# Edge transpose and edge counts merged into one bf16 matmul, with the hypergraph product and the W2 transposes moved to other PSUM banks

A Trainium2 kernel in raw Bass, reviewed for correctness before it was run.

## The reference

~~~python
import numpy as np
import jax
import jax.numpy as jnp
def _softmax(x, axis=-1):
    return jax.nn.softmax(x, axis=axis)
def _gelu(x):
    return jax.nn.gelu(x, approximate=True)
def _silu(x):
    return jax.nn.silu(x)
def _sigmoid(x):
    return jax.nn.sigmoid(x)
def _layernorm(x, axis=-1, eps=1e-05):
    m = jnp.mean(x, axis=axis, keepdims=True)
    v = jnp.var(x, axis=axis, keepdims=True)
    return (x - m) / jnp.sqrt(v + eps)
def _scatter_add(tgt, idx, src, axis=0):
    return tgt.at[idx].add(src)
def _segment_sum(src, seg, n):
    return jax.ops.segment_sum(src, seg, n)
kernel_name = 'mk_adj_resnorm_d2_adj_r2_251bb5'
def setup_inputs(seed: int=0):
    np.random.seed(seed)
    _w = jnp.asarray
    def _rec_inputs():
        import jax
        import jax.numpy as jnp
        _gk = jax.random.key(seed)
        x = -0.0003929 + 0.9999 * jax.random.normal(jax.random.fold_in(_gk, 1), (64, 128, 256), jnp.float32)
        _a = jax.random.bernoulli(jax.random.fold_in(_gk, 2), 0.03125, (64, 128, 128))
        _a = jnp.logical_or(_a, jnp.eye(128, dtype=bool))
        _af = _a.astype(jnp.float32)
        _af = _af * jax.random.uniform(jax.random.fold_in(_gk, 3), (64, 128, 128), jnp.float32, 0.05, 1)
        adj = _af
        return (x, adj)
    x, adj = _rec_inputs()
    def _L0_gnn_setup():
        import jax, jax.numpy as jnp
        import numpy as np
        EPS = 1e-06
        key = jax.random.key(seed)
        k1, k2, k3 = jax.random.split(key, 3)
        B, N, F, O = (8, 2048, 256, 256)
        x = jax.random.normal(k1, (B, N, F), dtype=jnp.float32)
        adj = jax.random.uniform(k2, (B, N, N), dtype=jnp.float32)
        W = jax.random.normal(k3, (O, 2 * F), dtype=jnp.float32) * (1.0 / np.sqrt(2 * F))
        return {'x': x, 'adj': adj, 'W': W}
    _L0_gnn_all = _L0_gnn_setup()
    _L0_gnn_in = {k: v for k, v in _L0_gnn_all.items() if k in ('W',)}
    del _L0_gnn_all
    def _L1_gnn_setup():
        import jax, jax.numpy as jnp
        import numpy as np
        EPS_LN = 1e-05
        def hypergraph_conv(x, adj, W, b):
            N, C, _ = adj.shape
            H = (adj != 0).astype(x.dtype)
            w = adj.reshape(N, -1)[:, :C]
            xw = jnp.einsum('ncd,hd->nch', x, W)
            Dn = jnp.einsum('nce,ne->nc', H, w)
            Dn = jnp.where(Dn > 0, 1.0 / Dn, 0.0)
            Be = H.sum(axis=1)
            Be = jnp.where(Be > 0, 1.0 / Be, 0.0)
            m = Be[:, :, None] * jnp.einsum('nce,nch->neh', H, xw)
            out = Dn[:, :, None] * jnp.einsum('nce,neh->nch', H, m)
            return out + b
        def layer_norm(x, g, b):
            mu = jnp.mean(x, axis=-1, keepdims=True)
            var = jnp.var(x, axis=-1, keepdims=True)
            return (x - mu) * jax.lax.rsqrt(var + EPS_LN) * g + b
        key = jax.random.key(seed)
        ks = jax.random.split(key, 4)
        N, C, Din, Dh, Dout = (16, 512, 256, 512, 256)
        x = jax.random.normal(ks[0], (N, C, Din), dtype=jnp.float32)
        adj = jax.random.uniform(ks[1], (N, C, C), dtype=jnp.float32, minval=0.1, maxval=1.0)
        W1 = jax.random.normal(ks[2], (Dh, Din), dtype=jnp.float32) * (1.0 / np.sqrt(Din))
        b1 = jnp.zeros((Dh,), dtype=jnp.float32)
        gamma = jnp.ones((Dh,), dtype=jnp.float32)
        beta = jnp.zeros((Dh,), dtype=jnp.float32)
        W2 = jax.random.normal(ks[3], (Dout, Dh), dtype=jnp.float32) * (1.0 / np.sqrt(Dh))
        b2 = jnp.zeros((Dout,), dtype=jnp.float32)
        return {'x': x, 'adj': adj, 'W1': W1, 'b1': b1, 'gamma': gamma, 'beta': beta, 'W2': W2, 'b2': b2}
    _L1_gnn_all = _L1_gnn_setup()
    _L1_gnn_in = {k: v for k, v in _L1_gnn_all.items() if k in ('W1', 'b1', 'gamma', 'beta', 'W2', 'b2')}
    del _L1_gnn_all
    return {'x': x, 'adj': adj, 'L0_gnn_W': _L0_gnn_in['W'], 'L1_gnn_W1': _L1_gnn_in['W1'], 'L1_gnn_b1': _L1_gnn_in['b1'], 'L1_gnn_gamma': _L1_gnn_in['gamma'], 'L1_gnn_beta': _L1_gnn_in['beta'], 'L1_gnn_W2': _L1_gnn_in['W2'], 'L1_gnn_b2': _L1_gnn_in['b2']}
def reference(x, adj, L0_gnn_W, L1_gnn_W1, L1_gnn_b1, L1_gnn_gamma, L1_gnn_beta, L1_gnn_W2, L1_gnn_b2):
    import jax
    import jax.numpy as jnp
    def _L0_gnn_ref(x, adj, W):
        import jax, jax.numpy as jnp
        import numpy as np
        EPS = 1e-06
        deg = jnp.sum(adj, axis=-1, keepdims=True)
        agg = jnp.einsum('bij,bjf->bif', adj, x) / jnp.maximum(deg, EPS)
        cat = jnp.concatenate([x, agg], axis=2)
        out = jnp.einsum('bnf,of->bno', cat, W)
        return jax.nn.relu(out)
    def _L1_gnn_ref(x, adj, W1, b1, gamma, beta, W2, b2):
        import jax, jax.numpy as jnp
        import numpy as np
        EPS_LN = 1e-05
        def hypergraph_conv(x, adj, W, b):
            N, C, _ = adj.shape
            H = (adj != 0).astype(x.dtype)
            w = adj.reshape(N, -1)[:, :C]
            xw = jnp.einsum('ncd,hd->nch', x, W)
            Dn = jnp.einsum('nce,ne->nc', H, w)
            Dn = jnp.where(Dn > 0, 1.0 / Dn, 0.0)
            Be = H.sum(axis=1)
            Be = jnp.where(Be > 0, 1.0 / Be, 0.0)
            m = Be[:, :, None] * jnp.einsum('nce,nch->neh', H, xw)
            out = Dn[:, :, None] * jnp.einsum('nce,neh->nch', H, m)
            return out + b
        def layer_norm(x, g, b):
            mu = jnp.mean(x, axis=-1, keepdims=True)
            var = jnp.var(x, axis=-1, keepdims=True)
            return (x - mu) * jax.lax.rsqrt(var + EPS_LN) * g + b
        h = jax.nn.relu(hypergraph_conv(x, adj, W1, b1))
        h = layer_norm(h, gamma, beta)
        y = hypergraph_conv(h, adj, W2, b2)
        return y + x
    x = _layernorm(x + _L0_gnn_ref(x, adj, L0_gnn_W), axis=-1)
    x = _layernorm(x + _L1_gnn_ref(x, adj, L1_gnn_W1, L1_gnn_b1, L1_gnn_gamma, L1_gnn_beta, L1_gnn_W2, L1_gnn_b2), axis=-1)
    return x
_drawn_inputs = setup_inputs
def setup_inputs(seed=0):
    import zlib
    import numpy as np
    out = dict(_drawn_inputs(seed))
    spreads = {'L1_gnn_b1': (0.0, 0.1),
     'L1_gnn_gamma': (1.0, 0.2),
     'L1_gnn_beta': (0.0, 0.1),
     'L1_gnn_b2': (0.0, 0.1)}
    factors = {}
    for name, (base, spread) in spreads.items():
        noise = np.random.default_rng([zlib.crc32(name.encode()), seed]).standard_normal(out[name].shape)
        drawn = base * np.exp(spread * noise) if base else spread * noise
        out[name] = jnp.asarray(drawn.astype(out[name].dtype))
    for name, factor in factors.items():
        out[name] = (out[name] * factor).astype(out[name].dtype)
    return out
~~~

## The kernel before

This version passed the check below.

~~~python
import concourse.bass as bass
from concourse import mybir
from contextlib import ExitStack
def gnn_hypergraph_kernel(nc: bass.Bass, x: bass.AP, adj: bass.AP, gnn_w: bass.AP, w1: bass.AP,
                          b1: bass.AP, gamma: bass.AP, beta: bass.AP, w2: bass.AP, b2: bass.AP,
                          out: bass.AP):
    fp32 = mybir.dt.float32
    fp32r = mybir.dt.float32r
    bf16 = mybir.dt.bfloat16
    ALU = mybir.AluOpType
    ACT = mybir.ActivationFunctionType
    AX = mybir.AxisListType
    GRAPHS, P, D = x.shape
    HID = w1.shape[0]
    KD = D // P
    KH = HID // P
    PAIRS = GRAPHS // 2
    EPS_DEG = 1e-6
    EPS_LN = 1e-5
    TINY = 1.17549435e-38
    STAT = D + 2
    x_d = x.rearrange("(n g) p d -> n p g d", g=2)
    adj_d = adj.rearrange("(n g) p e -> n p g e", g=2)
    out_d = out.rearrange("(n g) p d -> n p g d", g=2)
    ctx = ExitStack()
    with ctx:
        def sb(name, shape, dt=fp32):
            return ctx.enter_context(nc.sbuf_tensor(name, shape, dt))
        def sem(name):
            return ctx.enter_context(nc.semaphore(name))
        ident = sb("ident", [P, P])
        ident_bf = sb("ident_bf", [P, P], bf16)
        ones_col = sb("ones_col", [P, 2])
        ones_bf = sb("ones_bf", [P, 2], bf16)
        hid_mean = sb("hid_mean", [P, P])
        minus_half = sb("minus_half", [P, 2])
        floors = sb("floors", [P, 4])
        w0_raw = sb("w0_raw", [P, D // P, 2 * D])
        w1_raw = sb("w1_raw", [P, KH, D])
        w2_raw = sb("w2_raw", [P, D // P, HID])
        wab = [sb(f"wab_{part}", [P, KD, 2 * D], fp32r) for part in ("high", "low")]
        w1t = [sb(f"w1t_{part}", [P, KD, HID], fp32r) for part in ("high", "low")]
        w2t = sb("w2t", [P, KH, D])
        w2g = sb("w2g", [P, KH, D + 2])
        w2c = [sb(f"w2c_{part}", [P, KH, D + 2], fp32r) for part in ("high", "low")]
        b1_col = sb("b1_col", [P, KH])
        gamma_col = sb("gamma_col", [P, KH])
        beta_col = sb("beta_col", [P, KH])
        beta_wide = sb("beta_wide", [P, KH, P])
        b2_rows = sb("b2_rows", [P, D])
        b2_half = sb("b2_half", [P, D])
        beta_w2 = sb("beta_w2", [P, D])
        x_sb = sb("x_sb", [P, 2, 2, D])
        adj_sb = sb("adj_sb", [P, 2, 2, P])
        hub_sb = sb("hub_sb", [P, 2, 2, P])
        sums = sb("sums", [P, 4])
        safe = sb("safe", [P, 4])
        recips = sb("recips", [P, 4])
        dn = sb("dn", [P, 2])
        picked = sb("picked", [P, 2, P])
        edges = sb("edges", [P, 2, P], bf16)
        adj_n = sb("adj_n", [P, 2, P])
        edges_dn = sb("edges_dn", [P, 2, P])
        adj_t = sb("adj_t", [P, 2, 2, P])
        edges_dn_t = sb("edges_dn_t", [P, 2, P])
        counts = sb("counts", [P, 2])
        be = sb("be", [P, 2])
        edges_be_t = sb("edges_be_t", [P, 2, P])
        g_sb = sb("g_sb", [P, 2, 2, P])
        x_t = [sb(f"x_t_{part}", [P, 2, KD, P], fp32r) for part in ("high", "low")]
        yb_sb = sb("yb_sb", [P, 2, D])
        pre1 = sb("pre1", [P, 2, D])
        stats1 = sb("stats1", [P, 2, 6])
        mv1 = sb("mv1", [P, 2, 2])
        veps1 = sb("veps1", [P, 2])
        rstd1 = sb("rstd1", [P, 2])
        x1 = sb("x1", [P, 2, D])
        x1_b2 = sb("x1_b2", [P, 2, 2, D])
        u_t = [sb(f"u_t_{part}", [P, KD, 2, P], fp32r) for part in ("high", "low")]
        h = sb("h", [P, KH, 2, P])
        h_split = [sb(f"h_{part}", [P, KH, 2, P], fp32r) for part in ("high", "low")]
        h_sq = sb("h_sq", [P, KH, 2, P])
        h_sq2 = sb("h_sq2", [P, KH // 2, 2, P])
        h_sq1 = sb("h_sq1", [P, 2, P])
        hsum = sb("hsum", [P, 2, 2])
        mean_sq = sb("mean_sq", [P, 2])
        var_h = sb("var_h", [P, 2])
        veps_h = sb("veps_h", [P, 2])
        rstd_h = sb("rstd_h", [P, 2])
        q_sb = sb("q_sb", [P, 2, D])
        pre2 = sb("pre2", [P, 2, 2, D])
        stats2 = sb("stats2", [P, 2, 6])
        mv2 = sb("mv2", [P, 2, 2])
        veps2 = sb("veps2", [P, 2])
        rstd2 = sb("rstd2", [P, 2, 2])
        shift2 = sb("shift2", [P, 2, 2])
        out_sb = sb("out_sb", [P, 2, 2, D])
        bank = [ctx.enter_context(nc.psum_tensor(f"bank{i}", [P, 512], fp32)) for i in range(8)]
        ps_adj_t = bank[0][:, 0:2 * P]
        ps_edn_t = bank[0][:, 2 * P:4 * P]
        ps_edges_t = bank[1][:, 0:P].bitcast(bf16)
        ps_counts = bank[1][:, P:P + 2]
        ps_g = bank[1][:, 2 * P:4 * P]
        ps_x_t = bank[2]
        ps_y = [bank[3], bank[4]]
        ps_u_t = bank[5]
        ps_f = bank[2]
        ps_z = [bank[6], bank[7]]
        ps_q = [bank[6], bank[7]]
        s_w_in = [sem(f"w{i}_in") for i in range(3)]
        s_vectors_in = sem("vectors_in")
        s_consts = sem("consts")
        s_rows = sem("rows_ready")
        s_w_ps = [sem(f"w{i}_turned") for i in range(3)]
        s_w_hi = [sem(f"w{i}_high_ready") for i in range(3)]
        s_w_lo = [sem(f"w{i}_low_ready") for i in range(3)]
        s_w2t = sem("w2t_ready")
        s_w2g = sem("w2g_ready")
        s_beta_ps = sem("beta_in_psum")
        s_mean_ps = sem("mean_in_psum")
        s_beta_w2 = sem("beta_w2_ready")
        s_centred = sem("w2_centred")
        s_x_in = [sem(f"x_in{i}") for i in range(2)]
        s_adj_in = [sem(f"adj_in{i}") for i in range(2)]
        s_stored = [sem(f"stored{i}") for i in range(2)]
        s_sums = sem("sums_ready")
        s_safe = sem("safe_ready")
        s_recips = sem("recips_ready")
        s_dn = sem("dn_ready")
        s_prep = sem("prep_ready")
        s_adj_ps = sem("adj_transposed")
        s_adj_t = sem("adj_t_ready")
        s_edn_t = sem("edges_dn_t_ready")
        s_counts = sem("counts_ready")
        s_be = sem("be_ready")
        s_ebe_t = sem("edges_be_t_ready")
        s_g_ps = sem("g_in_psum")
        s_g = sem("g_ready")
        s_x_ps = sem("x_transposed")
        s_x_hi = sem("x_t_high_ready")
        s_x_t = sem("x_t_ready")
        s_y_ps = sem("y_in_psum")
        s_yb = sem("yb_ready")
        s_p_ps = sem("p_in_psum")
        s_pre1 = sem("pre1_ready")
        s_stats1 = sem("stats1_ready")
        s_mv1 = sem("mv1_ready")
        s_veps1 = sem("veps1_ready")
        s_rstd1 = sem("rstd1_ready")
        s_x1 = sem("x1_ready")
        s_x1_b2 = sem("x1_b2_ready")
        s_u_ps = sem("u_in_psum")
        s_u_hi = sem("u_t_high_ready")
        s_u_t = sem("u_t_ready")
        s_z_ps = sem("z_in_psum")
        s_h = sem("h_ready")
        s_h_hi = sem("h_high_ready")
        s_h_lo = sem("h_low_ready")
        s_h_sq = sem("h_sq_ready")
        s_h_sq2 = sem("h_sq2_ready")
        s_h_sq1 = sem("h_sq1_ready")
        s_q_ps = sem("q_in_psum")
        s_hsum = sem("hsum_ready")
        s_mean_sq = sem("mean_sq_ready")
        s_var_h = sem("var_h_ready")
        s_veps_h = sem("veps_h_ready")
        s_rstd_h = sem("rstd_h_ready")
        s_q = sem("q_ready")
        s_f_ps = sem("f_in_psum")
        s_pre2 = sem("pre2_ready")
        s_stats2 = sem("stats2_ready")
        s_mv2 = sem("mv2_ready")
        s_veps2 = sem("veps2_ready")
        s_rstd2 = sem("rstd2_ready")
        s_shift2 = sem("shift2_ready")
        s_out = sem("out_ready")
        HIGH, LOW = 0, 1
        PASSES = ((HIGH, HIGH), (HIGH, LOW), (LOW, HIGH))
        H_FIRST = [(HIGH, 0), (HIGH, 1), (LOW, 0), (LOW, 1), (HIGH, 2), (HIGH, 3)]
        H_LAST = [(LOW, 2), (LOW, 3)]
        def nth(i, c, per=1, k=0):
            return 2 * per * i + (per * c + k + 1)
        def loads(i, c):
            return 16 * i + 16 * (c // 2 + 1)
        def run(eng, step):
            for t in range(4):
                step(0, t)
            with eng.Fori(2, PAIRS // 2 - 2) as i:
                step(i, 0)
                step(i, 1)
            for t in range(PAIRS - 4, PAIRS + 3):
                step(0, t)
        def is_step(i, c, t):
            return isinstance(i, int) and c == t
        def live(i, c):
            return not isinstance(i, int) or 0 <= c < PAIRS
        def later(i, c, least):
            return not isinstance(i, int) or c >= least
        block = ctx.enter_context(nc.Block())
        @block.sync
        def _(sp):
            def load_adj(i, c):
                slot = c % 2
                if later(i, c, 2):
                    sp.wait_ge(s_prep, nth(i, c - 2, 3, 2))
                sp.dma_start(adj_sb[:, slot], adj_d[2 * i + c]).then_inc(s_adj_in[slot], 16)
                for g in range(2):
                    row = adj_d[2 * i + c, 0:1, g, :].to_broadcast([P, P])
                    sp.dma_start(hub_sb[:, slot, g], row).then_inc(s_adj_in[slot], 16)
            def load_x(i, c):
                slot = c % 2
                if later(i, c, 2):
                    sp.wait_ge(s_pre1, nth(i, c - 2, 2, 1))
                sp.dma_start(x_sb[:, slot], x_d[2 * i + c]).then_inc(s_x_in[slot], 16)
            load_x(0, 0)
            sp.dma_start(w0_raw[:, :, :], gnn_w.rearrange("(b p) f -> p b f", p=P)).then_inc(s_w_in[0], 16)
            load_adj(0, 0)
            sp.dma_start(w1_raw[:, :, :], w1.rearrange("(b p) f -> p b f", p=P)).then_inc(s_w_in[1], 16)
            load_x(0, 1)
            load_adj(0, 1)
            with nc.allow_non_contiguous_dma(reason="three vectors of 512, once"):
                for col, vec in ((b1_col, b1), (gamma_col, gamma), (beta_col, beta)):
                    sp.dma_start(col[:, :], vec.rearrange("(k p) -> p k", p=P)).then_inc(s_vectors_in, 16)
            sp.dma_start(b2_rows[:, :], b2.rearrange("(a d) -> a d", a=1).to_broadcast([P, D])).then_inc(s_vectors_in, 16)
            sp.dma_start(w2_raw[:, :, :], w2.rearrange("(b p) f -> p b f", p=P)).then_inc(s_w_in[2], 16)
            load_adj(0, 2)
            def step(i, c):
                if live(i, c + 3):
                    load_adj(i, c + 3)
                if live(i, c - 3):
                    sp.wait_ge(s_out, nth(i, c - 3, 2, 1))
                    sp.dma_start(out_d[2 * i + (c - 3)], out_sb[:, (c - 3) % 2]).then_inc(s_stored[(c - 3) % 2], 16)
                if live(i, c + 2):
                    load_x(i, c + 2)
            run(sp, step)
            for slot in range(2):
                sp.wait_ge(s_stored[slot], 16 * (PAIRS // 2))
        @block.gpsimd
        def _(pool):
            nc.gpsimd.memset(ident[:, :], 0.0).then_inc(s_consts, 1)
            nc.gpsimd.memset(ident_bf[:, :], 0.0).then_inc(s_consts, 1)
            nc.gpsimd.memset(ones_col[:, :], 1.0).then_inc(s_consts, 1)
            nc.gpsimd.memset(ones_bf[:, :], 1.0).then_inc(s_consts, 1)
            nc.gpsimd.memset(hid_mean[:, :], 1.0 / HID).then_inc(s_consts, 1)
            nc.gpsimd.memset(minus_half[:, :], -0.5).then_inc(s_consts, 1)
            nc.gpsimd.memset(floors[:, 0:2], EPS_DEG).then_inc(s_consts, 1)
            nc.gpsimd.memset(floors[:, 2:4], TINY).then_inc(s_consts, 1)
            nc.gpsimd.memset(w2g[:, :, D:D + 2], 1.0).then_inc(s_consts, 1)
            pool.wait_ge(s_consts, 9)
            for m in (ident, ident_bf):
                nc.gpsimd.affine_select(out=m[:, :], in_=m[:, :], compare_op=ALU.not_equal, fill=1.0,
                                        base=0, pattern=[[-1, P]], channel_multiplier=1).then_inc(s_consts, 1)
            pool.wait_ge(s_consts, 11)
            pool.wait_ge(s_rows, 1)
            def inverse_root(i, c, rstd, veps, s_veps, s_rstd):
                pool.wait_ge(s_veps, nth(i, c))
                nc.gpsimd.tensor_tensor(rstd, veps[:, :], minus_half[:, :], ALU.pow).then_inc(s_rstd, 1)
            def step(i, c):
                if live(i, c - 2):
                    inverse_root(i, c - 2, rstd_h[:, :], veps_h, s_veps_h, s_rstd_h)
                if live(i, c - 3):
                    inverse_root(i, c - 3, rstd2[:, (c - 3) % 2], veps2, s_veps2, s_rstd2)
                if live(i, c):
                    inverse_root(i, c, rstd1[:, :], veps1, s_veps1, s_rstd1)
                if live(i, c - 1):
                    for b in range(2):
                        pool.wait_ge(s_h_sq, nth(i, c - 1, 2, b))
                        nc.gpsimd.tensor_tensor(h_sq2[:, b], h_sq[:, 2 * b], h_sq[:, 2 * b + 1], ALU.add)\
                            .then_inc(s_h_sq2, 1)
                    pool.wait_ge(s_h_sq2, nth(i, c - 1, 2, 1))
                    nc.gpsimd.tensor_tensor(h_sq1[:, :], h_sq2[:, 0], h_sq2[:, 1], ALU.add).then_inc(s_h_sq1, 1)
                if live(i, c):
                    pool.wait_ge(s_x1, nth(i, c, 2, 1))
                    if later(i, c, 2):
                        pool.wait_ge(s_pre2, nth(i, c - 2, 2, 1))
                    for g in range(2):
                        nc.gpsimd.tensor_tensor(x1_b2[:, c % 2, g], x1[:, g], b2_half[:, :], ALU.add)\
                            .then_inc(s_x1_b2, 1)
            run(pool, step)
        @block.scalar
        def _(act):
            def copy_adj_t(i, c):
                act.wait_ge(s_adj_ps, nth(i, c))
                nc.scalar.activation(adj_t[:, c % 2], ps_adj_t, ACT.Copy).then_inc(s_adj_t, 1)
                nc.scalar.activation(edges_dn_t[:, :], ps_edn_t, ACT.Copy).then_inc(s_edn_t, 1)
            def scale_w2():
                for j in range(2):
                    act.wait_ge(s_w_ps[2], j + 1)
                    nc.scalar.activation(w2t[:, 2 * j:2 * j + 2], bank[5 + j][:, :], ACT.Copy).then_inc(s_w2t, 1)
                act.wait_ge(s_w2t, 2)
                for k in range(KH):
                    nc.scalar.activation(w2g[:, k, 0:D], w2t[:, k, :], ACT.Copy, scale=gamma_col[:, k:k + 1])\
                        .then_inc(s_w2g, 1)
            def copy_x_t(i, c):
                act.wait_ge(s_x_ps, nth(i, c))
                nc.scalar.activation(x_t[HIGH][:, :], ps_x_t[:, :], ACT.Copy).then_inc(s_x_hi, 1)
            def high_parts(n, parts, banks):
                for k in range(KD):
                    act.wait_ge(s_w_ps[n], k + 1)
                    nc.scalar.activation(parts[HIGH][:, k], banks[k][:, :], ACT.Copy).then_inc(s_w_hi[n], 1)
            def step(i, c):
                if live(i, c - 1):
                    act.wait_ge(s_u_ps, nth(i, c - 1))
                    nc.scalar.activation(u_t[HIGH][:, :], ps_u_t[:, :], ACT.Copy).then_inc(s_u_hi, 1)
                if live(i, c):
                    for g in range(2):
                        act.wait_ge(s_y_ps, nth(i, c, 2, g))
                        nc.scalar.activation(yb_sb[:, g], ps_y[g][:, D:2 * D], ACT.Copy).then_inc(s_yb, 1)
                if is_step(i, c, 0):
                    scale_w2()
                if live(i, c):
                    act.wait_ge(s_g_ps, nth(i, c))
                    if later(i, c, 2):
                        act.wait_ge(s_f_ps, nth(i, c - 2))
                    nc.scalar.activation(g_sb[:, c % 2], ps_g, ACT.Copy).then_inc(s_g, 1)
                if live(i, c - 1):
                    for m in range(KH):
                        act.wait_ge(s_z_ps, nth(i, c - 1, KH, m | 1))
                        nc.scalar.activation(h[:, m], ps_z[m // 2][:, (m % 2) * 2 * P:(m % 2 + 1) * 2 * P],
                                             ACT.Relu, bias=b1_col[:, m:m + 1]).then_inc(s_h, 1)
                        if m % 2:
                            act.wait_ge(s_h, nth(i, c - 1, KH, m))
                            nc.scalar.activation(h_split[HIGH][:, m - 1:m + 1], h[:, m - 1:m + 1], ACT.Copy)\
                                .then_inc(s_h_hi, 1)
                    for b in range(2):
                        nc.scalar.activation(h_sq[:, 2 * b:2 * b + 2], h[:, 2 * b:2 * b + 2], ACT.Square)\
                            .then_inc(s_h_sq, 1)
                if live(i, c + 1):
                    copy_x_t(i, c + 1)
                    copy_adj_t(i, c + 1)
                if live(i, c - 3):
                    act.wait_ge(s_shift2, nth(i, c - 3))
                    if later(i, c - 3, 2):
                        act.wait_ge(s_stored[(c - 3) % 2], loads(i, c - 5))
                    for g in range(2):
                        nc.scalar.activation(out_sb[:, (c - 3) % 2, g], pre2[:, (c - 3) % 2, g], ACT.Identity,
                                             bias=shift2[:, (c - 3) % 2, g:g + 1],
                                             scale=rstd2[:, (c - 3) % 2, g:g + 1]).then_inc(s_out, 1)
            high_parts(0, wab, ps_y)
            copy_x_t(0, 0)
            copy_adj_t(0, 0)
            high_parts(1, w1t, ps_z)
            act.wait_ge(s_vectors_in, 16 * 4)
            run(act, step)
        @block.vector
        def _(dve):
            def low_part(parts, full, s_high, s_low, value):
                dve.wait_ge(s_high, value)
                nc.vector.tensor_tensor(parts[LOW][:, :], full, parts[HIGH][:, :].bitcast(fp32), ALU.subtract)\
                    .then_inc(s_low, 1)
            def low_parts(n, parts, banks):
                for k in range(KD):
                    dve.wait_ge(s_w_hi[n], k + 1)
                    nc.vector.tensor_tensor(parts[LOW][:, k], banks[k][:, :], parts[HIGH][:, k].bitcast(fp32),
                                            ALU.subtract).then_inc(s_w_lo[n], 1)
            def centre_w2():
                dve.wait_ge(s_beta_ps, 1)
                nc.vector.tensor_copy(beta_w2[:, :], bank[7][:, 0:D]).then_inc(s_beta_w2, 1)
                dve.wait_ge(s_mean_ps, 1)
                nc.vector.tensor_tensor(w2g[:, :, 0:D], w2g[:, :, 0:D],
                                        bank[6][:, 0:D].unsqueeze(1).to_broadcast([P, KH, D]), ALU.subtract)\
                    .then_inc(s_centred, 1)
                dve.wait_ge(s_centred, 1)
                dve.wait_ge(s_consts, 11)
                nc.vector.tensor_copy(w2c[HIGH][:, :], w2g[:, :]).then_inc(s_w_hi[2], 1)
                low_part(w2c, w2g[:, :], s_w_hi[2], s_w_lo[2], 1)
            def prepare(i, c):
                slot = c % 2
                a = adj_sb[:, slot]
                dve.wait_ge(s_adj_in[slot], 3 * loads(i, c))
                nc.vector.tensor_reduce(sums[:, 0:2], a, AX.X, ALU.add).then_inc(s_sums, 1)
                for g in range(2):
                    nc.vector.scalar_tensor_tensor(
                        out=picked[:, g], in0=adj_sb[:, slot, g], scalar=0.0, in1=hub_sb[:, slot, g],
                        op0=ALU.not_equal, op1=ALU.mult, accum_out=sums[:, 2 + g:3 + g]).then_inc(s_sums, 1)
                if later(i, c, 1):
                    dve.wait_ge(s_adj_ps, nth(i, c - 1))
                nc.vector.tensor_scalar(edges[:, :], a, 0.0, None, ALU.not_equal).then_inc(s_prep, 1)
                dve.wait_ge(s_sums, nth(i, c, 3, 2))
                nc.vector.tensor_tensor(safe[:, :], sums[:, :], floors[:, :], ALU.max).then_inc(s_safe, 1)
                dve.wait_ge(s_safe, nth(i, c))
                nc.vector.reciprocal(recips[:, :], safe[:, :]).then_inc(s_recips, 1)
                dve.wait_ge(s_recips, nth(i, c))
                nc.vector.scalar_tensor_tensor(out=dn[:, :], in0=sums[:, 2:4], scalar=0.0, in1=recips[:, 2:4],
                                               op0=ALU.is_gt, op1=ALU.mult).then_inc(s_dn, 1)
                nc.vector.tensor_tensor(adj_n[:, :], a, recips[:, 0:2].unsqueeze(2).to_broadcast([P, 2, P]),
                                        ALU.mult).then_inc(s_prep, 1)
                dve.wait_ge(s_dn, nth(i, c))
                nc.vector.tensor_tensor(edges_dn[:, :], edges[:, :], dn[:, :].unsqueeze(2).to_broadcast([P, 2, P]),
                                        ALU.mult).then_inc(s_prep, 1)
            def invert_counts(i, c):
                dve.wait_ge(s_adj_ps, nth(i, c))
                nc.vector.tensor_scalar(counts[:, :], ps_counts, 1.0, None, ALU.max).then_inc(s_counts, 1)
                dve.wait_ge(s_counts, nth(i, c))
                nc.vector.reciprocal(be[:, :], counts[:, :]).then_inc(s_be, 1)
            def scale_edges(i, c):
                dve.wait_ge(s_be, nth(i, c))
                nc.vector.tensor_tensor(edges_be_t[:, :], ps_edges_t.rearrange("p (g e) -> p g e", g=2),
                                        be[:, :].unsqueeze(2).to_broadcast([P, 2, P]), ALU.mult)\
                    .then_inc(s_ebe_t, 1)
            def gather(i, c, pre, stats, s_pre, s_stats):
                for g in range(2):
                    dve.wait_ge(s_pre, nth(i, c, 2, g))
                    nc.vector.bn_stats(stats[:, g], pre[:, g]).then_inc(s_stats, 1)
                dve.wait_ge(s_stats, nth(i, c, 2, 1))
            def merge(i, c, stats, mv, veps, s_mv, s_veps):
                for g in range(2):
                    nc.vector.bn_aggr(mv[:, g], stats[:, g]).then_inc(s_mv, 1)
                dve.wait_ge(s_mv, nth(i, c, 2, 1))
                nc.vector.tensor_scalar(veps[:, :], mv[:, :, 1], EPS_LN, None, ALU.add).then_inc(s_veps, 1)
            def low_h(i, c, b):
                dve.wait_ge(s_h_hi, nth(i, c, 2, b))
                part = slice(2 * b, 2 * b + 2)
                nc.vector.tensor_tensor(h_split[LOW][:, part], h[:, part], h_split[HIGH][:, part].bitcast(fp32),
                                        ALU.subtract).then_inc(s_h_lo, 1)
            def step(i, c):
                if live(i, c - 1):
                    low_part(u_t, ps_u_t[:, :], s_u_hi, s_u_t, nth(i, c - 1))
                if live(i, c - 2):
                    dve.wait_ge(s_rstd_h, nth(i, c - 2))
                    for g in range(2):
                        nc.vector.scalar_tensor_tensor(
                            out=q_sb[:, g], in0=ps_q[g][:, 0:D], scalar=rstd_h[:, g:g + 1], in1=beta_w2[:, :],
                            op0=ALU.mult, op1=ALU.add).then_inc(s_q, 1)
                if live(i, c - 3):
                    merge(i, c - 3, stats2, mv2, veps2, s_mv2, s_veps2)
                if is_step(i, c, 0):
                    low_parts(1, w1t, ps_z)
                if live(i, c + 1):
                    prepare(i, c + 1)
                if live(i, c - 3):
                    dve.wait_ge(s_rstd2, nth(i, c - 3))
                    nc.vector.scalar_tensor_tensor(out=shift2[:, (c - 3) % 2], in0=mv2[:, :, 0], scalar=-1.0,
                                                   in1=rstd2[:, (c - 3) % 2],
                                                   op0=ALU.mult, op1=ALU.mult).then_inc(s_shift2, 1)
                if live(i, c):
                    dve.wait_ge(s_x_in[c % 2], loads(i, c))
                    for g in range(2):
                        dve.wait_ge(s_p_ps, nth(i, c, 2, g))
                        nc.vector.scalar_tensor_tensor(
                            out=pre1[:, g], in0=ps_y[g][:, 0:D], scalar=0.0, in1=x_sb[:, c % 2, g],
                            op0=ALU.max, op1=ALU.add).then_inc(s_pre1, 1)
                if live(i, c - 2):
                    dve.wait_ge(s_x1_b2, nth(i, c - 2, 2, 1))
                    dve.wait_ge(s_f_ps, nth(i, c - 2))
                    if later(i, c - 2, 2):
                        dve.wait_ge(s_out, nth(i, c - 4, 2, 1))
                    for g in range(2):
                        nc.vector.scalar_tensor_tensor(
                            out=pre2[:, c % 2, g], in0=x1_b2[:, c % 2, g], scalar=2.0, in1=ps_f[:, g * D:(g + 1) * D],
                            op0=ALU.mult, op1=ALU.add).then_inc(s_pre2, 1)
                if live(i, c):
                    gather(i, c, pre1, stats1, s_pre1, s_stats1)
                if live(i, c - 1):
                    low_h(i, c - 1, 0)
                if live(i, c):
                    merge(i, c, stats1, mv1, veps1, s_mv1, s_veps1)
                if live(i, c - 1):
                    low_h(i, c - 1, 1)
                if live(i, c):
                    dve.wait_ge(s_rstd1, nth(i, c))
                    if later(i, c, 1):
                        dve.wait_ge(s_x1_b2, nth(i, c - 1, 2, 1))
                    for g in range(2):
                        nc.vector.tensor_scalar(x1[:, g], pre1[:, g], mv1[:, g, 0:1], rstd1[:, g:g + 1],
                                                ALU.subtract, ALU.mult).then_inc(s_x1, 1)
                if live(i, c + 1):
                    low_part(x_t, ps_x_t[:, :], s_x_hi, s_x_t, nth(i, c + 1))
                if live(i, c - 2):
                    gather(i, c - 2, pre2[:, c % 2], stats2, s_pre2, s_stats2)
                if live(i, c + 1):
                    invert_counts(i, c + 1)
                if live(i, c - 1):
                    dve.wait_ge(s_q_ps, nth(i, c - 1))
                    for g in range(2):
                        nc.vector.tensor_copy(hsum[:, g], ps_q[g][:, D:D + 3:2]).then_inc(s_hsum, 1)
                    dve.wait_ge(s_hsum, nth(i, c - 1, 2, 1))
                    nc.vector.scalar_tensor_tensor(out=mean_sq[:, :], in0=hsum[:, :, 0], scalar=1.0 / HID ** 2,
                                                   in1=hsum[:, :, 0], op0=ALU.mult, op1=ALU.mult).then_inc(s_mean_sq, 1)
                if live(i, c + 1):
                    scale_edges(i, c + 1)
                if live(i, c - 1):
                    dve.wait_ge(s_mean_sq, nth(i, c - 1))
                    nc.vector.scalar_tensor_tensor(out=var_h[:, :], in0=hsum[:, :, 1], scalar=1.0 / HID,
                                                   in1=mean_sq[:, :], op0=ALU.mult, op1=ALU.subtract).then_inc(s_var_h, 1)
                    dve.wait_ge(s_var_h, nth(i, c - 1))
                    nc.vector.tensor_scalar(veps_h[:, :], var_h[:, :], 0.0, EPS_LN, ALU.max, ALU.add).then_inc(s_veps_h, 1)
                if is_step(i, c, 0):
                    centre_w2()
            dve.wait_ge(s_consts, 11)
            prepare(0, 0)
            low_parts(0, wab, ps_y)
            low_part(x_t, ps_x_t[:, :], s_x_hi, s_x_t, 1)
            invert_counts(0, 0)
            scale_edges(0, 0)
            dve.wait_ge(s_vectors_in, 16 * 4)
            nc.vector.tensor_scalar(b2_half[:, :], b2_rows[:, :], 0.5, None, ALU.mult).then_inc(s_rows, 1)
            nc.vector.tensor_copy(beta_wide[:, :, :], beta_col[:, :].unsqueeze(2).to_broadcast([P, KH, P]))\
                .then_inc(s_rows, 1)
            run(dve, step)
        @block.tensor
        def _(pe):
            mm = nc.tensor.matmul
            pe.wait_ge(s_consts, 11)
            def turn_weights(n, jobs):
                pe.wait_ge(s_w_in[n], 16)
                for dst, blocks in jobs:
                    for b, src in enumerate(blocks):
                        last = nc.tensor.transpose(dst[:, b * P:(b + 1) * P], src, ident[:, :])
                    last.then_inc(s_w_ps[n], 1)
            def turn_w0():
                turn_weights(0, [(ps_y[k], [w0_raw[:, b, f * D + k * P:f * D + (k + 1) * P]
                                            for f in range(2) for b in range(D // P)]) for k in range(KD)])
            def turn_w1():
                turn_weights(1, [(ps_z[k], [w1_raw[:, b, k * P:(k + 1) * P] for b in range(KH)]) for k in range(KD)])
            def turn_w2():
                pe.wait_ge(s_w_lo[1], KD)
                turn_weights(2, [(bank[5 + j], [w2_raw[:, b, k * P:(k + 1) * P] for k in (2 * j, 2 * j + 1)
                                            for b in range(D // P)]) for j in range(2)])
            def reduce_w2():
                pe.wait_ge(s_rows, 2)
                pe.wait_ge(s_w2g, KH)
                for k in range(KH):
                    last = mm(bank[7][:, 0:D], beta_wide[:, k, :], w2t[:, k, :], start=(k == 0), stop=(k == KH - 1))
                last.then_inc(s_beta_ps, 1)
                for k in range(KH):
                    last = mm(bank[6][:, 0:D], hid_mean[:, :], w2g[:, k, 0:D], start=(k == 0), stop=(k == KH - 1))
                last.then_inc(s_mean_ps, 1)
            def turn_x(i, c):
                slot = c % 2
                pe.wait_ge(s_x_in[slot], loads(i, c))
                if later(i, c, 1):
                    pe.wait_ge(s_x_t, nth(i, c - 1))
                if later(i, c, 3):
                    pe.wait_ge(s_pre2, nth(i, c - 3, 2, 1))
                for g in range(2):
                    for k in range(KD):
                        last = nc.tensor.transpose(ps_x_t[:, (g * KD + k) * P:(g * KD + k + 1) * P],
                                                   x_sb[:, slot, g, k * P:(k + 1) * P], ident[:, :])
                last.then_inc(s_x_ps, 1)
            def turn_adj(i, c):
                pe.wait_ge(s_prep, nth(i, c, 3, 2))
                if later(i, c, 1):
                    pe.wait_ge(s_adj_t, nth(i, c - 1))
                    pe.wait_ge(s_edn_t, nth(i, c - 1))
                    pe.wait_ge(s_g, nth(i, c - 1))
                for g in range(2):
                    nc.tensor.transpose(ps_adj_t[:, g * P:(g + 1) * P], adj_n[:, g], ident[:, :])
                    nc.tensor.transpose(ps_edn_t[:, g * P:(g + 1) * P], edges_dn[:, g], ident[:, :])
                    nc.tensor.transpose(ps_edges_t[:, g * P:(g + 1) * P], edges[:, g], ident_bf[:, :])
                    last = mm(ps_counts[:, g:g + 1], edges[:, g], ones_bf[:, 0:1], start=True, stop=True)
                last.then_inc(s_adj_ps, 1)
            def product(dst, blocks, left, right):
                for n, (a, b) in enumerate(PASSES):
                    for k in range(blocks):
                        last = mm(dst, left(a, k), right(b, k), start=(n == 0 and k == 0),
                                  stop=(n == len(PASSES) - 1 and k == blocks - 1))
                return last
            def step(i, c):
                if live(i, c):
                    pe.wait_ge(s_x_t, nth(i, c))
                    for g in range(2):
                        if later(i, c, 1):
                            pe.wait_ge(s_pre1, nth(i, c - 1, 2, g))
                        last = product(ps_y[g][:, :], KD, lambda a, k: x_t[a][:, g, k, :], lambda b, k: wab[b][:, k, :])
                        last.then_inc(s_y_ps, 1)
                if is_step(i, c, 0):
                    turn_w2()
                if live(i, c):
                    pe.wait_ge(s_ebe_t, nth(i, c))
                    pe.wait_ge(s_edn_t, nth(i, c))
                    for g in range(2):
                        last = mm(ps_g[:, g * P:(g + 1) * P], edges_be_t[:, g, :], edges_dn_t[:, g, :],
                                  start=True, stop=True)
                    last.then_inc(s_g_ps, 1)
                if live(i, c - 2):
                    for g in range(2):
                        pe.wait_ge(s_q, nth(i, c - 2, 2, g))
                        last = mm(ps_f[:, g * D:(g + 1) * D], g_sb[:, c % 2, g, :], q_sb[:, g, :],
                                  start=True, stop=True)
                    last.then_inc(s_f_ps, 1)
                if live(i, c):
                    pe.wait_ge(s_adj_t, nth(i, c))
                    for g in range(2):
                        pe.wait_ge(s_yb, nth(i, c, 2, g))
                        mm(ps_y[g][:, 0:D], adj_t[:, c % 2, g, :], yb_sb[:, g, :], start=False, stop=True,
                           skip_group_check=True)\
                            .then_inc(s_p_ps, 1)
                if live(i, c - 1):
                    if is_step(i, c, 1):
                        pe.wait_ge(s_beta_w2, 1)
                        pe.wait_ge(s_centred, 1)
                    pe.wait_ge(s_u_t, nth(i, c - 1))
                    if later(i, c - 1, 1):
                        pe.wait_ge(s_q, nth(i, c - 2, 2, 1))
                    for m in range(KH):
                        last = product(ps_z[m // 2][:, (m % 2) * 2 * P:(m % 2 + 1) * 2 * P], KD,
                                       lambda a, k: w1t[a][:, k, m * P:(m + 1) * P], lambda b, k: u_t[b][:, k])
                        last.then_inc(s_z_ps, 1)
                if live(i, c + 1):
                    turn_x(i, c + 1)
                    turn_adj(i, c + 1)
                if is_step(i, c, 0):
                    reduce_w2()
                if live(i, c - 1):
                    if is_step(i, c, 1):
                        pe.wait_ge(s_w_lo[2], 1)
                    for order in (H_FIRST, H_LAST):
                        for g in range(2):
                            for part, m in order:
                                if g == 0 and m % 2 == 0:
                                    pe.wait_ge((s_h_hi, s_h_lo)[part], nth(i, c - 1, 2, m // 2))
                                for other in ((HIGH, LOW) if part == HIGH else (HIGH,)):
                                    mm(ps_q[g][:, 0:D + 2], h_split[part][:, m, g, :], w2c[other][:, m, :],
                                       start=((part, m, other) == (HIGH, 0, HIGH)), stop=((part, m) == H_LAST[-1]))
                if live(i, c):
                    pe.wait_ge(s_g, nth(i, c))
                    for g in range(2):
                        pe.wait_ge(s_x1, nth(i, c, 2, g))
                        for k in range(KD):
                            last = mm(ps_u_t[:, (k * 2 + g) * P:(k * 2 + g + 1) * P], x1[:, g, k * P:(k + 1) * P],
                                      g_sb[:, c % 2, g, :], start=True, stop=True)
                    last.then_inc(s_u_ps, 1)
                if live(i, c - 1):
                    pe.wait_ge(s_h_sq1, nth(i, c - 1))
                    for g in range(2):
                        last = mm(ps_q[g][:, STAT:STAT + 1], h_sq1[:, g, :], ones_col[:, 0:1], start=True, stop=True)
                    last.then_inc(s_q_ps, 1)
            turn_w0()
            turn_x(0, 0)
            turn_adj(0, 0)
            turn_w1()
            pe.wait_ge(s_w_lo[0], KD)
            run(pe, step)
_INS = ['x', 'adj', 'L0_gnn_W', 'L1_gnn_W1', 'L1_gnn_b1', 'L1_gnn_gamma', 'L1_gnn_beta', 'L1_gnn_W2', 'L1_gnn_b2']
_OUTS = [((64, 128, 256), 'float32')]
def kernel(**inputs):
    import numpy as _np
    import concourse.bacc as _bacc
    from concourse import mybir as _mybir
    from concourse.bass_utils import run_bass_kernel_spmd as _run
    nc = _bacc.Bacc("TRN2", target_bir_lowering=False, num_devices=1)
    arrays, args = {}, []
    for name in _INS:
        a = _np.ascontiguousarray(inputs[name])
        arrays[f"in_{name}_dram"] = a
        args.append(nc.dram_tensor(f"in_{name}_dram", a.shape, _mybir.dt.from_np(a.dtype), kind="ExternalInput").ap())
    for i, (shape, dtype) in enumerate(_OUTS):
        dt = _mybir.dt.from_np(_np.dtype(dtype))
        args.append(nc.dram_tensor(f"out_{i}_dram", shape, dt, kind="ExternalOutput").ap())
    gnn_hypergraph_kernel(nc, *args)
    r = _run(nc, [arrays], core_ids=[0])
    got = tuple(r.results[0][f"out_{i}_dram"] for i in range(len(_OUTS)))
    return got[0]
~~~

## The change

The bf16 transposes of the incidence matrix and the separate one-column count matmuls become one matmul per graph against `ident_ones`, an identity with two columns of ones beside it. One product thus leaves the transposed edges and the edge counts side by side in fp32 in bank 1. The hypergraph product `ps_g` moves to bank 5, where it takes turns with `ps_u_t`, so the next pair's adjacency work no longer waits for the copy of `g`. The one-time W2 transposes move to banks 6 and 7 to leave bank 5 free.

~~~diff
--- before.py
+++ after.py
@@ -28,11 +28,10 @@
             return ctx.enter_context(nc.sbuf_tensor(name, shape, dt))
         def sem(name):
             return ctx.enter_context(nc.semaphore(name))
         ident = sb("ident", [P, P])
-        ident_bf = sb("ident_bf", [P, P], bf16)
+        ident_ones = sb("ident_ones", [P, P + 2], bf16)
         ones_col = sb("ones_col", [P, 2])
-        ones_bf = sb("ones_bf", [P, 2], bf16)
         hid_mean = sb("hid_mean", [P, P])
         minus_half = sb("minus_half", [P, 2])
         floors = sb("floors", [P, 4])
         w0_raw = sb("w0_raw", [P, D // P, 2 * D])
@@ -97,11 +96,10 @@
         out_sb = sb("out_sb", [P, 2, 2, D])
         bank = [ctx.enter_context(nc.psum_tensor(f"bank{i}", [P, 512], fp32)) for i in range(8)]
         ps_adj_t = bank[0][:, 0:2 * P]
         ps_edn_t = bank[0][:, 2 * P:4 * P]
-        ps_edges_t = bank[1][:, 0:P].bitcast(bf16)
-        ps_counts = bank[1][:, P:P + 2]
-        ps_g = bank[1][:, 2 * P:4 * P]
+        ps_edges_t = bank[1][:, 0:2 * (P + 2)].rearrange("p (g e) -> p g e", g=2)
+        ps_g = bank[5][:, 0:2 * P]
         ps_x_t = bank[2]
         ps_y = [bank[3], bank[4]]
         ps_u_t = bank[5]
         ps_f = bank[2]
@@ -237,19 +235,19 @@
                 sp.wait_ge(s_stored[slot], 16 * (PAIRS // 2))
         @block.gpsimd
         def _(pool):
             nc.gpsimd.memset(ident[:, :], 0.0).then_inc(s_consts, 1)
-            nc.gpsimd.memset(ident_bf[:, :], 0.0).then_inc(s_consts, 1)
+            nc.gpsimd.memset(ident_ones[:, 0:P], 0.0).then_inc(s_consts, 1)
             nc.gpsimd.memset(ones_col[:, :], 1.0).then_inc(s_consts, 1)
-            nc.gpsimd.memset(ones_bf[:, :], 1.0).then_inc(s_consts, 1)
+            nc.gpsimd.memset(ident_ones[:, P:P + 2], 1.0).then_inc(s_consts, 1)
             nc.gpsimd.memset(hid_mean[:, :], 1.0 / HID).then_inc(s_consts, 1)
             nc.gpsimd.memset(minus_half[:, :], -0.5).then_inc(s_consts, 1)
             nc.gpsimd.memset(floors[:, 0:2], EPS_DEG).then_inc(s_consts, 1)
             nc.gpsimd.memset(floors[:, 2:4], TINY).then_inc(s_consts, 1)
             nc.gpsimd.memset(w2g[:, :, D:D + 2], 1.0).then_inc(s_consts, 1)
             pool.wait_ge(s_consts, 9)
-            for m in (ident, ident_bf):
-                nc.gpsimd.affine_select(out=m[:, :], in_=m[:, :], compare_op=ALU.not_equal, fill=1.0,
+            for m in (ident, ident_ones):
+                nc.gpsimd.affine_select(out=m[:, 0:P], in_=m[:, 0:P], compare_op=ALU.not_equal, fill=1.0,
                                         base=0, pattern=[[-1, P]], channel_multiplier=1).then_inc(s_consts, 1)
             pool.wait_ge(s_consts, 11)
             pool.wait_ge(s_rows, 1)
             def inverse_root(i, c, rstd, veps, s_veps, s_rstd):
@@ -285,9 +283,9 @@
                 nc.scalar.activation(edges_dn_t[:, :], ps_edn_t, ACT.Copy).then_inc(s_edn_t, 1)
             def scale_w2():
                 for j in range(2):
                     act.wait_ge(s_w_ps[2], j + 1)
-                    nc.scalar.activation(w2t[:, 2 * j:2 * j + 2], bank[5 + j][:, :], ACT.Copy).then_inc(s_w2t, 1)
+                    nc.scalar.activation(w2t[:, 2 * j:2 * j + 2], bank[6 + j][:, :], ACT.Copy).then_inc(s_w2t, 1)
                 act.wait_ge(s_w2t, 2)
                 for k in range(KH):
                     nc.scalar.activation(w2g[:, k, 0:D], w2t[:, k, :], ACT.Copy, scale=gamma_col[:, k:k + 1])\
                         .then_inc(s_w2g, 1)
@@ -389,14 +387,14 @@
                 nc.vector.tensor_tensor(edges_dn[:, :], edges[:, :], dn[:, :].unsqueeze(2).to_broadcast([P, 2, P]),
                                         ALU.mult).then_inc(s_prep, 1)
             def invert_counts(i, c):
                 dve.wait_ge(s_adj_ps, nth(i, c))
-                nc.vector.tensor_scalar(counts[:, :], ps_counts, 1.0, None, ALU.max).then_inc(s_counts, 1)
+                nc.vector.tensor_scalar(counts[:, :], ps_edges_t[:, :, P], 1.0, None, ALU.max).then_inc(s_counts, 1)
                 dve.wait_ge(s_counts, nth(i, c))
                 nc.vector.reciprocal(be[:, :], counts[:, :]).then_inc(s_be, 1)
             def scale_edges(i, c):
                 dve.wait_ge(s_be, nth(i, c))
-                nc.vector.tensor_tensor(edges_be_t[:, :], ps_edges_t.rearrange("p (g e) -> p g e", g=2),
+                nc.vector.tensor_tensor(edges_be_t[:, :], ps_edges_t[:, :, 0:P],
                                         be[:, :].unsqueeze(2).to_broadcast([P, 2, P]), ALU.mult)\
                     .then_inc(s_ebe_t, 1)
             def gather(i, c, pre, stats, s_pre, s_stats):
                 for g in range(2):
@@ -514,9 +512,9 @@
             def turn_w1():
                 turn_weights(1, [(ps_z[k], [w1_raw[:, b, k * P:(k + 1) * P] for b in range(KH)]) for k in range(KD)])
             def turn_w2():
                 pe.wait_ge(s_w_lo[1], KD)
-                turn_weights(2, [(bank[5 + j], [w2_raw[:, b, k * P:(k + 1) * P] for k in (2 * j, 2 * j + 1)
+                turn_weights(2, [(bank[6 + j], [w2_raw[:, b, k * P:(k + 1) * P] for k in (2 * j, 2 * j + 1)
                                             for b in range(D // P)]) for j in range(2)])
             def reduce_w2():
                 pe.wait_ge(s_rows, 2)
                 pe.wait_ge(s_w2g, KH)
@@ -542,14 +540,14 @@
                 pe.wait_ge(s_prep, nth(i, c, 3, 2))
                 if later(i, c, 1):
                     pe.wait_ge(s_adj_t, nth(i, c - 1))
                     pe.wait_ge(s_edn_t, nth(i, c - 1))
-                    pe.wait_ge(s_g, nth(i, c - 1))
+                    pe.wait_ge(s_ebe_t, nth(i, c - 1))
                 for g in range(2):
                     nc.tensor.transpose(ps_adj_t[:, g * P:(g + 1) * P], adj_n[:, g], ident[:, :])
                     nc.tensor.transpose(ps_edn_t[:, g * P:(g + 1) * P], edges_dn[:, g], ident[:, :])
-                    nc.tensor.transpose(ps_edges_t[:, g * P:(g + 1) * P], edges[:, g], ident_bf[:, :])
-                    last = mm(ps_counts[:, g:g + 1], edges[:, g], ones_bf[:, 0:1], start=True, stop=True)
+                for g in range(2):
+                    last = mm(ps_edges_t[:, g, 0:P + 2], edges[:, g], ident_ones[:, :], start=True, stop=True)
                 last.then_inc(s_adj_ps, 1)
             def product(dst, blocks, left, right):
                 for n, (a, b) in enumerate(PASSES):
                     for k in range(blocks):
@@ -568,8 +566,10 @@
                     turn_w2()
                 if live(i, c):
                     pe.wait_ge(s_ebe_t, nth(i, c))
                     pe.wait_ge(s_edn_t, nth(i, c))
+                    if later(i, c, 1):
+                        pe.wait_ge(s_u_t, nth(i, c - 1))
                     for g in range(2):
                         last = mm(ps_g[:, g * P:(g + 1) * P], edges_be_t[:, g, :], edges_dn_t[:, g, :],
                                   start=True, stop=True)
                     last.then_inc(s_g_ps, 1)
~~~

## The check

The check is the build for the chip, then a run in the instruction-level simulator with its race detector on. The run must end, and the outputs must be finite and agree with the reference within bounds. The ways it can end:

A. it passes
B. a data race: two accesses to the same memory (SBUF, PSUM or DRAM) that nothing orders, a PSUM bank conflict among them
C. a semaphore race: a wait that different increments can meet, or an increment or clear that is not ordered with a wait and can change what the wait sees
D. deadlock or hang: instructions wait on each other for ever, whether the build finds the cycle, the simulator stops, or the run times out
E. NaN or inf turns up in an output or on the way
F. wrong values: finite, but they differ from the reference by more than the check allows
G. a read of memory that was never written or still holds another tile's data, or an access out of bounds
H. the build refuses the kernel: no space, an operand or instruction that the hardware rules do not allow, or a check of the builder such as low-precision accumulation
I. the chip stops the program with an error

## The review, before the run

Sizes: PAIRS = 32, KD = 2, KH = 4. Steps 0–3 are unrolled, the loop covers pairs 4–27, and the tail runs steps 28–34.

**Bank 5, now shared by `ps_g` and `ps_u_t`.** This place deserves the least trust.
- g(c) overwrites columns 0:256, where u(c-1) may still be in use. The new `pe.wait_ge(s_u_t, nth(i, c - 1))` covers it. `s_u_t` rises when DVE's `low_part` has read the bank, and that read itself waits for ACT's high copy through `s_u_hi`. Both readers are done.
- u(c) overwrites g(c). The existing `pe.wait_ge(s_g, nth(i, c))` puts ACT's copy to `g_sb` first.
- ACT's read of g(c) follows `s_g_ps`, hence `s_u_t(c-1)`, so it cannot meet DVE's read in the same bank.
- Count: in the loop at c = 0 the wait is 2i, and pairs 0..2i-1 give exactly 2i increments. At c = 0 of the first step nothing has used bank 5, because W2 has left it.

**Deadlock through the earlier wait.**
- g(c) now needs the opening instructions of ACT's and DVE's step c: `u_t[HIGH]`, then `low_part(u_t, ...)`.
- Those need `s_u_ps(c-1)` and the ends of both engines' step c-1. These rest on PE results of step c-1, such as `s_q_ps(c-2)`, `s_x_ps(c)` and `s_adj_ps(c)`. Nothing there waits for g(c).
- PE already waited for the same value before z(c-1). The next increment needs u(c), which PE issues after both waits.

**Bank 1.**
- PE writes two blocks of 130 fp32, 1040 bytes of 2048. Each matmul is closed with `start=True, stop=True`. The second start clears written-bits but keeps data, as the PSUM page of the Trainium skill says, and nothing accumulates there.
- Only DVE reads it. `pe.wait_ge(s_ebe_t, nth(i, c - 1))` in `turn_adj` follows `scale_edges`, which through `s_be` follows the `counts` read.

**The dropped `s_g` wait in `turn_adj`.**
- It guarded the old `ps_g` in bank 1. Bank 0 keeps its `s_adj_t` and `s_edn_t` waits.
- `edges_dn_t` is rewritten by ACT only after ACT's own wait on `s_g_ps(c)`.
- `edges_be_t` is rewritten after `s_adj_ps(c+1)`, which PE raises after g(c). DVE has also waited on `s_x_hi(c+1)`, which ACT issues after its copy of g(c).

**Banks 6 and 7 at start-up.**
- `turn_w2` waits `s_w_lo[1]` for KD = 2, so both W1 banks have been read by ACT and DVE.
- `reduce_w2` waits for four `s_w2g` increments, all after `act.wait_ge(s_w2t, 2)`, so both W2 banks are drained before beta and the mean land there.
- z(0) waits `s_beta_w2` and `s_centred`. No z or q work is live in step 0.

**Constants.** Nine memsets and two `affine_select` still make 11. Columns 0:P are zeroed and then given the diagonal, and P:P+2 are ones, so all 130 columns are written before PE's wait for 11. No use of `ident_bf` or `ones_bf` remains.

**Values and layout.**
- Output[e, j] = sum over c of edges[c, e]·I[c, j] = edges[j, e]. Column P is the sum over c of edges[c, e], the count that Be needs. Zeros and ones in bf16 summed in fp32 are exact.
- `ps_edges_t[:, :, P]` is [128, 2], matching `counts`. `ps_edges_t[:, :, 0:P]` is [128, 2, 128], matching `edges_be_t`.

**Legality.** Operands are bf16 by bf16 into fp32 PSUM, N = 130. The second block starts at byte 520, a multiple of 4. The DVE operations take one PSUM input each. SBUF use is unchanged at 268 bytes per partition for the replaced constants together with `ones_col`.

**`edges` reuse.** `prepare` waits for the previous pair's `s_adj_ps`, which now rides on the final merged matmul, after every transpose.

Chances: A 93%, B 2.5%, C 0.5%, D 1%, E 0.3%, F 0.7%, G 0.5%, H 1.3%, I 0.2%.

Forecast: A

## The result

The version passed the check.

## An earlier try

An earlier version of this change failed with a data race:

~~~text
PsumBankConflict: PSUM bank conflict (core 0): Activation READ(bank5) and the earlier PE WRITE(bank5) both use PSUM bank 5, partitions 0-31, and nothing orders them: the earlier instruction is PE instruction #48 and engine Activation is only synchronized with PE instructions through #42. Two engines may not access one 2048-byte PSUM bank within the same 32-partition quadrant at the same time, reads included and whether or not their bytes overlap (here partitions 0-127 on PE and 0-127 on Activation): the bank is one single-ported RAM per partition and the hardware does not arbitrate. On trn2 the NEFF runs to completion and NRT reports TRAINIUM_NC_ERROR_TYPE_PSUM_COLLISION (NRT_EXEC_COMPLETED_WITH_ERR, code 1004), a colliding read can return corrupted data and a colliding Activation or DVE write is mostly dropped; measured for every pairing of a PE write, an Activation read or write and a DVE read or write in one block, clean across quadrants and across banks. Order the two with a semaphore wait, or put them on different banks. (neuron-cc's scheduler fences such pairs, in a pass concourse does not run; Tile serializes the accesses to each PSUM bank.)
[cut]
~~~

From that version to this one:

~~~diff
--- before.py
+++ after.py
@@ -284,7 +284,7 @@
             def scale_w2():
                 for j in range(2):
                     act.wait_ge(s_w_ps[2], j + 1)
-                    nc.scalar.activation(w2t[:, 2 * j:2 * j + 2], bank[5 + j][:, :], ACT.Copy).then_inc(s_w2t, 1)
+                    nc.scalar.activation(w2t[:, 2 * j:2 * j + 2], bank[6 + j][:, :], ACT.Copy).then_inc(s_w2t, 1)
                 act.wait_ge(s_w2t, 2)
                 for k in range(KH):
                     nc.scalar.activation(w2g[:, k, 0:D], w2t[:, k, :], ACT.Copy, scale=gamma_col[:, k:k + 1])\
@@ -513,7 +513,7 @@
                 turn_weights(1, [(ps_z[k], [w1_raw[:, b, k * P:(k + 1) * P] for b in range(KH)]) for k in range(KD)])
             def turn_w2():
                 pe.wait_ge(s_w_lo[1], KD)
-                turn_weights(2, [(bank[5 + j], [w2_raw[:, b, k * P:(k + 1) * P] for k in (2 * j, 2 * j + 1)
+                turn_weights(2, [(bank[6 + j], [w2_raw[:, b, k * P:(k + 1) * P] for k in (2 * j, 2 * j + 1)
                                             for b in range(D // P)]) for j in range(2)])
             def reduce_w2():
                 pe.wait_ge(s_rows, 2)
~~~

## Why

**Bank 5 in the first step.** The earlier try decides this place. It differs from this version only in two lines, which used `bank[5 + j]` for the W2 transposes and for ACT's copy of them.

In PE's first step, `turn_w2()` comes before the two `ps_g` matmuls. Those matmuls wait only for `s_ebe_t` and `s_edn_t`, because `later(i, c, 1)` is false at c = 0. Nothing made them wait for ACT's copy into `w2t`.

The report's numbers fit, if each transpose and matmul counts once, starting at 1:
- `turn_w0` 8, `turn_x` 4, `turn_adj` 6 and `turn_w1` 8 make 26.
- The twelve y matmuls make 38.
- The first W2 bank is 39–42, the second 43–46, and g(0) is 47–48.

ACT had waited for `s_w_ps[2]` at 1, which reaches #42. The clash is with #48. Those g writes also fall on columns 0:256, where the k = 0 part of transposed W2 lay.

In the version before the change this could not happen. `ps_g` was in bank 1, and the first use of bank 5 after W2 was u(0), behind `reduce_w2` and its `pe.wait_ge(s_w2g, KH)`.

**Banks 6 and 7 for W2.** `pe.wait_ge(s_w_lo[1], KD)` follows ACT's and DVE's reads of W1. `pe.wait_ge(s_w2g, KH)` follows `act.wait_ge(s_w2t, 2)`, so ACT has read both banks before beta and the mean land there. Moving only one of the two `bank[6 + j]` lines would have made ACT read one bank that W2 does not fill and take the wrong half of W2 from the other (not run).

**Bank 5 in later steps.** On PE, u(c-1) comes near the end of step c-1, then y(c), then g(c).
- The new `pe.wait_ge(s_u_t, nth(i, c - 1))` holds g(c) until DVE's `low_part` has read the bank, and that follows ACT's read through `s_u_hi`. No other semaphore PE has waited on by then depends on those reads, so leaving this wait out would let g(c) meet them (not run).
- In the other direction, `pe.wait_ge(s_g, nth(i, c))` was needed for the operand `g_sb`. It now also puts ACT's read of `ps_g` before u(c).

The new wait closes no cycle. Its increment comes from the opening instructions of ACT's and DVE's step c, which need u(c-1), and u(c-1) stands before g(c) in PE order.

**Bank 1.** DVE reads counts and transposed edges, and `s_ebe_t` follows both reads. PE already waits for that value before g(c), so the same wait in `turn_adj(i, c + 1)` repeats an ordering that program order gives.

**Values.** With `edges` stationary, the identity columns give its transpose and column P gives the column sum. Zeros and ones are exact in bf16, and the sums stay at or below 128. `ident_ones` is fully written before PE passes 11.

The tool text of the earlier try is cut. It does not show whether that version had further faults. Speed is not shown for either version.

## On a chip

No run on a chip is shown, so neither the result there nor any gain in time is known. The stakes on bank 5 rest on the PSUM page of the Trainium skill: two engines on one bank and quadrant are not arbitrated, and a colliding read can return wrong data, so the semaphore order must hold at any engine timing.

## The review in hindsight

The deciding step was right: "At c = 0 of the first step nothing has used bank 5, because W2 has left it." That is exactly the place where the earlier try failed. The review also closed the new home of W2 at both ends, with `s_w_lo[1]` and with the four `s_w2g` increments behind `act.wait_ge(s_w2t, 2)`. Its choice of bank 5 as the place deserving least trust was sound.

One remark can be added. Under bank 1 it names `pe.wait_ge(s_ebe_t, nth(i, c - 1))` in `turn_adj`, and what it says of that wait is true. PE has already waited for that value before the g matmuls of the same step, so the order holds without that line too.

## What to carry to other kernels

When a repeating product moves to another PSUM bank, list every user of that bank, one-time setup included, and check the first trip on its own, because a guarded wait such as `later(i, c, 1)` is absent there. A setup user that was safe beside a late writer need not be safe beside an earlier one. Count a bank as shared even where the columns differ, since two engines must not be on the same bank and quadrant at once.
